# A change to a kernel

A Trainium2 kernel in raw Bass for eight cores. Each change is traced through the code before it is run; then its result is given, and at the end why.

## The inputs

From the reference program:

~~~python
kernel_name = 'mk_conv_preact_d1_conv_nchw96_1f175a'
_drawn_inputs = setup_inputs
def setup_inputs(seed: int = 0):
    np.random.seed(seed)
    _w = jnp.asarray
    def _rec_inputs():
        import jax
        import jax.numpy as jnp
        _gk = jax.random.key(seed)
        x = -0.0002221 + 1 * jax.random.normal(jax.random.fold_in(_gk, 1), (4, 96, 256, 256), jnp.float32)
        return x
    x = _rec_inputs()
    def _L0_conv_setup():
        import jax, jax.numpy as jnp
        import numpy as np
        from jax import lax
        DIM = 96
        HID = int(DIM * 2.0)
        C2 = HID * 2
        P = 8
        B, H, W = (4, 256, 256)
        def _dwconv(x, w):
            return lax.conv_general_dilated(x, w, window_strides=(1, 1), padding='SAME', feature_group_count=x.shape[1], dimension_numbers=('NCHW', 'OIHW', 'NCHW'))
        key = jax.random.key(seed)
        ks = jax.random.split(key, 7)
        x = jax.random.normal(ks[0], (B, DIM, H, W), dtype=jnp.float32)
        w_in = jax.random.normal(ks[1], (C2, DIM), dtype=jnp.float32) * (1.0 / np.sqrt(DIM))
        w_dw = jax.random.normal(ks[2], (C2, 1, 3, 3), dtype=jnp.float32) * (1.0 / 3.0)
        w_dw3 = jax.random.normal(ks[3], (HID, 1, 3, 3), dtype=jnp.float32) * (1.0 / 3.0)
        w_dw5 = jax.random.normal(ks[4], (HID, 1, 5, 5), dtype=jnp.float32) * (1.0 / 5.0)
        fft_filt = jnp.ones((C2, 1, 1, P, P // 2 + 1), dtype=jnp.float32)
        w_out = jax.random.normal(ks[5], (DIM, HID), dtype=jnp.float32) * (1.0 / np.sqrt(HID))
        return {'x': x, 'w_in': w_in, 'w_dw': w_dw, 'w_dw3': w_dw3, 'w_dw5': w_dw5, 'fft_filt': fft_filt, 'w_out': w_out}
    _L0_conv_all = _L0_conv_setup()
    _L0_conv_in = {k: v for k, v in _L0_conv_all.items() if k in ('w_in', 'w_dw', 'w_dw3', 'w_dw5', 'fft_filt', 'w_out', )}
    del _L0_conv_all
    return {
        "x": x,
        "L0_conv_w_in": _L0_conv_in["w_in"],
        "L0_conv_w_dw": _L0_conv_in["w_dw"],
        "L0_conv_w_dw3": _L0_conv_in["w_dw3"],
        "L0_conv_w_dw5": _L0_conv_in["w_dw5"],
        "L0_conv_fft_filt": _L0_conv_in["fft_filt"],
        "L0_conv_w_out": _L0_conv_in["w_out"],
    }
def setup_inputs(seed=0):
    import zlib
    import numpy as np
    out = dict(_drawn_inputs(seed))
    spreads = {'L0_conv_fft_filt': (1.0, 0.2)}
    factors = {}
    for name, (base, spread) in spreads.items():
        noise = np.random.default_rng([zlib.crc32(name.encode()), seed]).standard_normal(out[name].shape)
        drawn = base * np.exp(spread * noise) if base else spread * noise
        out[name] = jnp.asarray(drawn.astype(out[name].dtype))
    for name, factor in factors.items():
        out[name] = (out[name] * factor).astype(out[name].dtype)
    return out
~~~

## The kernel

This version passes the check below. Parts that the changes do not touch are left out, as marked.

~~~python
from contextlib import ExitStack
import concourse.bass as bass
from concourse import mybir
F32 = mybir.dt.float32
F32R = mybir.dt.float32r
ALU = mybir.AluOpType
AF = mybir.ActivationFunctionType
B, DIM, H, W = 4, 96, 256, 256
NCORES = 2 * B
HID = 2 * DIM
C2 = 2 * HID
CT = C2 // 128
HALF = H // 2
P8 = 8
F64 = P8 * P8
NR = HALF // P8 + 1
NM = W // P8
NPATCH = NR * NM
NT = HALF // P8
NJ = W // 16 + 1
OFF = 3
TILES = NT * NJ
ABOVE = ((2, 1), (2, 0))
BESIDE = ((0, 3), (0, 4), (2, 1), (2, 0))
KFEAT = 99
GROUP_P, GROUP_Q = range(0, 63), range(63, KFEAT)
NROW, NSIDE, NTOP = 14 * P8, 4 * P8, 48
SIDE = P8 + NSIDE
WIDE = 68
PIECE = 4
PIECES = (NROW + NSIDE + NTOP) // PIECE
SINGLE = PIECES - NTOP // 2 // PIECE
BLOCKS = SINGLE + 2 * (PIECES - SINGLE)
CHUNK = 96
COLUMNS = tuple(range(0, NM, 2)) + tuple(range(1, NM, 2))
OWN = NM * NT
KEPT = TILES - NT
GROW = 128 * KEPT + NTOP * NM
EPS = 1e-5
def wait(eng, sem, value):
    if value > 0:
        eng.wait_ge(sem, value)
def dram(tensor, offset, dims):
    return bass.AP(tensor.tensor, offset, dims)
def view(ap, start, dims):
    return bass.AP(ap.tensor, ap.offset + start, [list(ap.ap[0])] + dims)
def stage_spectra(nc, io, keep):
    STEP = 1024
    NSTEP = (H - NR * P8) * W // STEP
    GP = 16
    GROUPS = NPATCH // 2 // GP
    UNIT = 8
    UNITS = NPATCH // 2 // UNIT
    X_RING, P_RING = 7, 4
    PART = NR * P8 / H
    with ExitStack() as ctx:
        sb = lambda name, shape, dt=F32: ctx.enter_context(nc.sbuf_tensor(name, shape, dt))
        sem = lambda name: ctx.enter_context(nc.semaphore(name))
        ps = ctx.enter_context(nc.psum_tensor("psA", [128, 8, 512], F32))
        U_RING = 3
        MEAN, VAR, BIAS, FEAT = 6, 7, 6, 6
        FILT_AT = ((FEAT, 2 * HID), (FEAT, 2 * HID + F64), (FEAT + 1, 2 * HID))
        xhat, w_parts = keep["xhat"], keep["w_parts"]
        xs = sb("xs", [DIM, X_RING, STEP])
        xp = sb("xp", [128, P_RING, GP, DIM])
        stats_rest = sb("stats_rest", [DIM, NSTEP * STEP // 512, 6])
        stats_wave = sb("stats_wave", [DIM, UNITS, 6])
        squares = sb("squares", [DIM, 2 * UNIT, F64 - 1])
        power_act = sb("power_act", [DIM, UNITS // 2])
        stats_zero = sb("stats_zero", [DIM, 2, 6])
# ... lines 71 to 74 left out
        power_odd = sb("power_odd", [DIM, 1])[:]
        w_in = sb("w_in", [DIM, C2])
        w_scaled = sb("w_scaled", [DIM, C2])
        group = sb("group", [DIM, DIM])
        mix = sb("mix", [40, F64])
        filt = sb("filt", [40, C2])
        sel3, sel5 = sb("sel3", [81, 2, 128]), sb("sel5", [75, 3, 2, 128])
        q3 = sb("q3", [81, 2, HID])
        q5 = sb("q5", [75, 2, 3, HID])
        dft = sb("dft", [128, 128])
        dft_in = sem("dft_in")
        params = sem("params")
        x_in = [sem(f"x_in{k}") for k in range(X_RING)]
        xp_in = [sem(f"xp_in{k}") for k in range(P_RING)]
        x_used, zero_used = sem("x_used"), sem("zero_used")
        waves_used = [sem("waves_used_dve"), sem("waves_used_act")]
        products = sem("products")
        feat_ps, feat_high, feat_low, feat_sb = sem("feat_ps"), sem("feat_high"), sem("feat_low"), sem("feat_sb")
        spectra, kept = sem("spectra"), sem("kept")
        channel, g_mean, g_in, g_var = sem("channel"), sem("g_mean"), sem("g_in"), sem("g_var")
        var_eps, root, shifts, bias_ps = sem("var_eps"), sem("root"), sem("shifts"), sem("bias_ps")
        vchain = sem("vchain")
        block = ctx.enter_context(nc.Block())
        PARAMS = 11
        @block.sync
        def _(sp):
            def load_patches(g):
                wait(sp, spectra, (g - P_RING + 1) * (GP // UNIT))
                sp.dma_start(xp[:, g % P_RING], io["x_patches"][:, g * GP:(g + 1) * GP]).then_inc(xp_in[g % P_RING], 16)
            sp.dma_start(dft[:], io["dft"]).then_inc(dft_in, 16)
            for g in range(P_RING - 1):
                load_patches(g)
            for dst, src in ((q3[:, 0], io["q3a"]), (q3[:, 1], io["q3b"]), (q5[:, 0], io["q5a"]), (q5[:, 1], io["q5b"]),
                             (sel3[:], io["sel3"]), (sel5[:], io["sel5"]), (mix[:], io["mix"]), (filt[:], io["filt"]),
                             (w_in[:], io["w_in"]), (group[:], io["group"]),
                             (xhat[DIM:DIM + 1].rearrange("p f n -> p (f n)"), io["bias_row"])):
                sp.dma_start(dst, src).then_inc(params, 16)
            for g in range(P_RING - 1, GROUPS):
                load_patches(g)
        @block.vector
        def _(v):
            def chain(ins):
                chain.n += 1
                ins.then_inc(vchain, 1)
                v.wait_ge(vchain, chain.n)
            chain.n = 0
            def rest(n):
                v.wait_ge(x_in[n % X_RING], 16 * (n // X_RING + 1))
                for j in range(STEP // 512):
                    ins = v.bn_stats(stats_rest[:, n * (STEP // 512) + j, :], xs[:, n % X_RING, j * 512:(j + 1) * 512])
                ins.then_inc(x_used, 1)
            def waves(u):
                v.wait_ge(kept, u + 1)
                for h in range(2):
                    ins = v.bn_stats(stats_wave[:, u + h, :],
                                     ps[0:DIM, 2 * (u % U_RING) + h].rearrange("p (n f) -> p n f", f=F64)[:, :, 1:])
                ins.then_inc(waves_used[0], 1)
            def zero_frequency(h):
                v.wait_ge(kept, (h + 1) * UNITS // 2)
                v.bn_stats(stats_zero[:, h, :], xhat[0:DIM, 0, h * NPATCH // 2:(h + 1) * NPATCH // 2]).then_inc(zero_used, 1)
            v.memset(part[:], PART)
            for n in range(GROUPS):
                for u in range(n * GP // UNIT, (n + 1) * GP // UNIT):
                    if u % 2 == 0:
                        waves(u)
                    if u < NSTEP:
                        rest(u)
                    if u == NSTEP:
                        v.wait_ge(x_used, NSTEP)
                        v.bn_aggr(mv[:, 0], stats_rest[:].rearrange("p a b -> p (a b)"))
                    if u == UNITS // 2 + 1:
                        zero_frequency(0)
                if n == 8:
                    for h in range(2):
                        v.wait_ge(feat_high, h + 1)
                        v.tensor_tensor(keep["feat"][1][:, h].rearrange("p t s -> p s t"), ps[:, FEAT + h, 0:2 * HID].rearrange("p (s t) -> p s t", s=2),
                                        keep["feat"][0][:, h].bitcast(F32).rearrange("p t s -> p s t"), ALU.subtract).then_inc(feat_low, 1)
                if n == 2:
                    v.wait_ge(params, 16 * PARAMS)
                    v.tensor_tensor(q3[:, 0], q3[:, 0], q3[:, 1], ALU.mult).then_inc(products, 1)
                    v.tensor_tensor(q5[:, 0], q5[:, 0], q5[:, 1], ALU.mult).then_inc(products, 1)
            zero_frequency(1)
            v.wait_ge(waves_used[0], UNITS // 2)
            v.wait_ge(waves_used[1], UNITS // 2)
            v.bn_aggr(mv[:, 1], stats_wave[:].rearrange("p a b -> p (a b)"))
            v.tensor_reduce(power_odd, power_act[:], mybir.AxisListType.X, ALU.add)
            v.wait_ge(zero_used, 2)
            chain(v.bn_aggr(mv[:, 2], stats_zero[:].rearrange("p a b -> p (a b)")))
            (mean_rest, var_rest), (mean_wave, var_wave), (mean_zero, var_zero) = ((mv[:, k, 0:1], mv[:, k, 1:2]) for k in range(3))
            v.scalar_tensor_tensor(gap, mean_zero, 1 / P8, mean_rest, ALU.mult, ALU.subtract)
            v.scalar_tensor_tensor(power, mean_wave, mean_wave, var_wave, ALU.mult, ALU.add)
            chain(v.scalar_tensor_tensor(var_p, power_odd, (F64 - 1) / 2 / (UNITS // 2 * 2 * UNIT * (F64 - 1)), var_zero, ALU.mult, ALU.add))
            v.scalar_tensor_tensor(mean, gap, PART, mean_rest, ALU.mult, ALU.add).then_inc(channel, 1)
            v.scalar_tensor_tensor(spread, gap, gap, part[:], ALU.mult, ALU.mult)
            chain(v.scalar_tensor_tensor(var_p, power, (F64 - 1) / 2, var_p, ALU.mult, ALU.add))
            chain(v.tensor_scalar(spread, spread, var_rest, 1 - PART, ALU.add, ALU.mult))
            chain(v.scalar_tensor_tensor(var, var_p, PART / F64, spread, ALU.mult, ALU.add))
            v.wait_ge(channel, 1)
            v.wait_ge(g_mean, 1)
            chain(v.tensor_tensor(dev, mean, ps[0:DIM, MEAN, 0:1], ALU.subtract))
            v.scalar_tensor_tensor(vin, dev, dev, var, ALU.mult, ALU.add).then_inc(g_in, 1)
            v.wait_ge(g_var, 1)
            v.tensor_scalar(ve, ps[0:DIM, VAR, 0:1], EPS, None, ALU.add).then_inc(var_eps, 1)
            v.wait_ge(root, 1)
            chain(v.reciprocal(r, sd))
            v.wait_ge(var_eps, 1)
            chain(v.scalar_tensor_tensor(step, r, r, ve, ALU.mult, ALU.mult))
            chain(v.tensor_scalar(step, step, -0.5, 1.5, ALU.mult, ALU.add))
            chain(v.tensor_tensor(scale, r, step, ALU.mult))
            v.scalar_tensor_tensor(shift, ps[0:DIM, MEAN, 0:1], -float(P8), scale, ALU.mult, ALU.mult).then_inc(shifts, 1)
            chain(v.tensor_scalar(w_scaled[:], w_in[:], scale, None, ALU.mult))
            chain(v.tensor_copy(w_parts[0][0:DIM], w_scaled[:]))
            v.tensor_tensor(w_parts[1][0:DIM], w_scaled[:], w_parts[0][0:DIM].bitcast(F32), ALU.subtract)
            v.wait_ge(bias_ps, 1)
            chain(v.tensor_copy(w_parts[0][DIM:DIM + 1], ps[0:1, BIAS, 0:C2]))
            v.tensor_tensor(w_parts[1][DIM:DIM + 1], ps[0:1, BIAS, 0:C2], w_parts[0][DIM:DIM + 1].bitcast(F32), ALU.subtract)
        @block.tensor
        def _(pe):
            pe.wait_ge(dft_in, 16)
            for u in range(UNITS):
                g, at = divmod(u * UNIT, GP)
                if at == 0:
                    pe.wait_ge(xp_in[g % P_RING], 16 * (g // P_RING + 1))
                wait(pe, kept, u - U_RING + 1)
                wait(pe, waves_used[(u - U_RING) % 2], (u - U_RING) // 2 + 1)
                for n in range(UNIT):
                    ins = pe.matmul(ps[0:DIM, 2 * (u % U_RING) + n // 4, n % 4 * 128:(n % 4 + 1) * 128], xp[:, g % P_RING, at + n], dft[:],
                                    start=True, stop=True)
                ins.then_inc(spectra, 1)
                if u == 10:
                    pe.wait_ge(products, 2)
                    for h in range(2):
                        pe.matmul(ps[:, FEAT + h, 0:HID], sel3[:, h], q3[:, 0], start=True, stop=True)
                        for k in range(3):
                            pe.matmul(ps[:, FEAT + h, HID:2 * HID], sel5[:, k, h], q5[:, 0, k], start=(k == 0), stop=(k == 2))
                    for ct, (bank, at) in enumerate(FILT_AT):
                        ins = pe.matmul(ps[:, bank, at:at + F64], filt[:, ct * 128:(ct + 1) * 128], mix[:], start=True, stop=True)
                    ins.then_inc(feat_ps, 1)
            pe.wait_ge(feat_sb, 1)
            pe.wait_ge(feat_low, 2)
            pe.wait_ge(channel, 1)
            pe.matmul(ps[0:DIM, MEAN, 0:1], group[:], mean, start=True, stop=True).then_inc(g_mean, 1)
            pe.wait_ge(g_in, 1)
            pe.matmul(ps[0:DIM, VAR, 0:1], group[:], vin, start=True, stop=True).then_inc(g_var, 1)
            pe.wait_ge(shifts, 1)
            pe.matmul(ps[0:1, BIAS, 0:C2], shift, w_in[:], start=True, stop=True).then_inc(bias_ps, 1)
        @block.scalar
        def _(act):
            def load_rest(n):
                wait(act, x_used, n - X_RING + 1)
                act.dma_start(xs[:, n % X_RING], io["x_rest"][:, n * STEP:(n + 1) * STEP]).then_inc(x_in[n % X_RING], 16)
            for n in range(X_RING - 2):
                load_rest(n)
            for u in range(UNITS):
                if u + X_RING - 2 < NSTEP:
                    load_rest(u + X_RING - 2)
                act.wait_ge(spectra, u + 1)
                first = 2 * (u % U_RING)
                act.copy(xhat[0:DIM, :, 2 * UNIT * u:2 * UNIT * (u + 1)],
                         ps[0:DIM, first:first + 2].rearrange("p b (n f) -> p f (b n)", f=F64)).then_inc(kept, 1)
                if u % 2:
                    wait(act, waves_used[1], u // 2)
                    act.activation(squares[:], view(ps[0:DIM, first], 1, [[F64, 2 * UNIT], [1, F64 - 1]]), AF.Square,
                                   accum_out=power_act[:, u // 2:u // 2 + 1]).then_inc(waves_used[1], 1)
                if u == 14:
                    act.wait_ge(feat_ps, 1)
                    for h in range(2):
                        act.copy(keep["feat"][0][:, h].rearrange("p t s -> p s t"),
                                 ps[:, FEAT + h, 0:2 * HID].rearrange("p (s t) -> p s t", s=2)).then_inc(feat_high, 1)
                    for ct, (bank, at) in enumerate(FILT_AT):
                        ins = act.copy(keep["filt"][:, ct], ps[:, bank, at:at + F64])
                    ins.then_inc(feat_sb, 1)
            act.wait_ge(var_eps, 1)
            act.activation(sd, ve, AF.Sqrt).then_inc(root, 1)
def stage_mix(nc, keep, scratch):
    FQ = 2
    STEPS = F64 // FQ
    HALVES = NPATCH // 2
    X_RING, Y_RING = 4, 6
    AHEAD = 2
    UNITS = 4
    PASSES = ((0, 0), (1, 0), (0, 1))
    with ExitStack() as ctx:
        sb = lambda name, shape, dt=F32: ctx.enter_context(nc.sbuf_tensor(name, shape, dt))
        sem = lambda name: ctx.enter_context(nc.semaphore(name))
        ps = ctx.enter_context(nc.psum_tensor("psB", [128, 8, 512], F32))
        xhat, w_parts = keep["xhat"], keep["w_parts"]
        xt = [sb(f"xt{k}", [DIM + 1, X_RING, FQ, NPATCH], F32R) for k in ("_high", "_low")]
        y = sb("y", [128, Y_RING, FQ, NPATCH])
        high_set, low_set, mixed = sem("high_set"), sem("low_set"), sem("mixed")
        copied = [sem("copied_dve"), sem("copied_act")]
        stored = [sem(f"y_stored{k}") for k in range(Y_RING)]
        block = ctx.enter_context(nc.Block())
        def copy_unit(eng, scaled, n):
            slot = n // FQ % Y_RING
            wait(eng, stored[slot], all_stored(slot, n // FQ // Y_RING))
            eng.wait_ge(mixed, n + 1)
            bank = 2 * (n % UNITS)
            filt = keep["filt"][:, n // FQ % CT, n // (CT * FQ) * FQ + n % FQ:][:, 0:1]
            scaled(y[:, slot, n % FQ].rearrange("p (h n) -> p h n", h=2), ps[:, bank:bank + 2, 0:HALVES], filt).then_inc(copied[n % 2], 1)
        runs = [[(max(ct * 128, s * HID), min((ct + 1) * 128, (s + 1) * HID), s) for s in range(2)] for ct in range(CT)]
        runs = [[run for run in group if run[0] < run[1]] for group in runs]
        def all_stored(slot, times):
            return 16 * times * len(runs[slot % CT])
        @block.sync
        def _(sp):
            for n in range(STEPS * CT):
                step, ct = divmod(n, CT)
                for k in range(2):
                    sp.wait_ge(copied[k], n + 1)
                for first, last, s in runs[ct]:
                    sp.dma_start(dram(scratch["y"], (((first - s * HID) * F64 + step * FQ) * 2 + s) * NPATCH,
                                      [[F64 * 2 * NPATCH, last - first], [2 * NPATCH, FQ], [1, NPATCH]]),
                                 y[first - ct * 128:last - ct * 128, n % Y_RING]).then_inc(stored[n % Y_RING], 16)
            for k in range(Y_RING):
                sp.wait_ge(stored[k], all_stored(k, STEPS * CT // Y_RING))
        @block.scalar
        def _(act):
            def high(h):
                wait(act, mixed, (h - X_RING + 1) * CT * FQ)
                act.copy(xt[0][:, h % X_RING], xhat[:, h * FQ:(h + 1) * FQ]).then_inc(high_set, 1)
            for h in range(AHEAD):
                high(h)
            for h in range(STEPS):
                for ct in range(CT):
                    copy_unit(act, lambda out, p, filt: act.activation(out, p, AF.Copy, scale=filt), (h * CT + ct) * FQ + 1)
                    if ct == 0 and h + AHEAD < STEPS:
                        high(h + AHEAD)
        @block.vector
        def _(v):
            def low(h):
                v.wait_ge(high_set, h + 1)
                v.tensor_tensor(xt[1][:, h % X_RING], xhat[:, h * FQ:(h + 1) * FQ], xt[0][:, h % X_RING].bitcast(F32), ALU.subtract).then_inc(low_set, 1)
            for h in range(AHEAD):
                low(h)
            for h in range(STEPS):
                for ct in range(CT):
                    copy_unit(v, lambda out, p, filt: v.tensor_scalar(out, p, filt, None, ALU.mult), (h * CT + ct) * FQ)
                    if ct == 1 and h + AHEAD < STEPS:
                        low(h + AHEAD)
        @block.tensor
        def _(pe):
            for n in range(STEPS * CT * FQ):
                h, ct, f = n // (CT * FQ), n // FQ % CT, n % FQ
                pe.wait_ge(low_set, h + 1)
                wait(pe, copied[n % 2], (n - UNITS) // 2 + 1)
                for i, (wk, xk) in enumerate(PASSES):
                    for half in range(2):
                        ins = pe.matmul(ps[:, 2 * (n % UNITS) + half, 0:HALVES], w_parts[wk][:, ct * 128:(ct + 1) * 128],
                                        xt[xk][:, h % X_RING, f, half * HALVES:(half + 1) * HALVES], start=(i == 0), stop=(i == 2))
                ins.then_inc(mixed, 1)
def stage_conv(nc, io, keep, scratch):
    PASSES = ((0, 0), (1, 0), (0, 1))
    D_RING, H_RING, L_RING = 5, 3, 3
    C_RING = 2 * L_RING
    AHEAD = 2
    SMALL_RING = 3
    B_RING = 4
    MAKE_RING = 4
    O_RING = 3
    G_RING = 3
    TOPS = 4
    ROW, LEAD = 24, 8
    MAT = (4 * ROW + LEAD) * P8
    with ExitStack() as ctx:
        sb = lambda name, shape, dt=F32: ctx.enter_context(nc.sbuf_tensor(name, shape, dt))
        sem = lambda name: ctx.enter_context(nc.semaphore(name))
        ps = ctx.enter_context(nc.psum_tensor("psC", [128, 8, 512], F32))
        OUT, TOP = (0, O_RING), 6
# ... lines 344 to 355 left out
        TOP_AT, SIDE_AT = G_RING * TILES, G_RING * TILES + 2 * TOPS * NTOP
# ... lines 357 to 373 left out
        CLEARS = 4
        block = ctx.enter_context(nc.Block())
        def user(n):
            chunk, k = divmod(n, BLOCKS)
            return chunk * PIECES + min(k, SINGLE + (k - SINGLE) // 2)
        def keep_piece(eng, copy, n):
            k = n % PIECES
            eng.wait_ge(made_ps, n + 1)
            for store, first, size in ((m_row, 0, NROW), (m_side, NROW, NSIDE), (m_top, NROW + NSIDE, NTOP)):
                if first <= k * PIECE < first + size:
                    own_at = k * PIECE - first
                    out = store[:, :, own_at:own_at + PIECE]
            copy(out, view(ps[:], n % MAKE_RING * 1024, [[1, 2 * CHUNK], [256, PIECE]])).then_inc(made[n % 2], 1)
        def own_patches(t):
            return view(d[:, t % D_RING], 0, [[NPATCH, 2], [NR, NM], [1, NT]])
        def split(y, slot):
            return y[:, slot].rearrange("p s (m r) -> p s m r", r=NT)
        def top_part(t, s):
            return view(ps[s * NM:(s + 1) * NM, TOP + t // TOPS % 2], s * NTOP, [[2 * NTOP, TOPS], [1, NTOP]])
        def own_rows(p):
            at = 2 * p % CHUNK
            return m_row[:, 2 * at:2 * at + 4]
        def padded(m, p):
            return view(m[:, p % 2], LEAD * P8, [[ROW * P8, 4], [1, NROW]])
        @block.sync
        def _(sp):
            def load(t):
                wait(sp, low_set, t - D_RING + 1)
                wait(sp, small_in, t - D_RING + 1)
                for par in range(2):
                    sp.dma_start(d[par * F64:(par + 1) * F64, t % D_RING].rearrange("p s n -> p (s n)")[:, 0:2 * NPATCH - 1],
                                 dram(scratch["y"], t * F64 * 2 * NPATCH + par, [[2 * NPATCH, F64], [1, 2 * NPATCH - 1]])).then_inc(d_in[t % D_RING], 16)
            def store(t):
                sp.wait_ge(gated, t + 1)
                left = OFF * P8
                sp.dma_start(dram(scratch["g"], t * GROW, [[KEPT, left], [1, KEPT]]), gt[0:left, t % G_RING, 0:KEPT]).then_inc(g_out[t % G_RING], 16)
                sp.dma_start(dram(scratch["g"], t * GROW + left * KEPT, [[KEPT, 128 - left], [1, KEPT]]),
                             gt[left:128, t % G_RING, NT:TILES]).then_inc(g_out[t % G_RING], 16)
                if t % TOPS == TOPS - 1:
                    sp.wait_ge(top_gated, t // TOPS + 1)
                    sp.dma_start(dram(scratch["g"], (t - TOPS + 1) * GROW + 128 * KEPT, [[NTOP, NM], [GROW, TOPS], [1, NTOP]]),
                                 gt_top[:, t // TOPS % 2]).then_inc(top_out, 16)
            def load_basis(n):
                if n % BLOCKS == 0:
                    for k in range(G_RING):
                        wait(sp, g_out[k], 32 * (n // BLOCKS * CHUNK // G_RING))
                    wait(sp, top_out, 16 * (n // BLOCKS * CHUNK // TOPS))
                wait(sp, basis_cast, n - B_RING + 1)
                sp.dma_start(basis[:, n % B_RING], io["basis"][n % BLOCKS]).then_inc(basis_in[n % B_RING], 16)
            for n in range(B_RING):
                load_basis(n)
            for t in range(D_RING):
                load(t)
            for n in range(B_RING, BLOCKS):
                load_basis(n)
            for t in range(HID):
                if t % CHUNK and t + D_RING < HID:
                    load(t + D_RING)
                if t:
                    store(t - 1)
                if t % CHUNK == 0:
                    for k in range(BLOCKS if t else 0):
                        load_basis(t // CHUNK * BLOCKS + k)
                    load(t + D_RING)
            store(HID - 1)
            for k in range(G_RING):
                sp.wait_ge(g_out[k], 32 * (HID // G_RING))
            sp.wait_ge(top_out, 16 * (HID // TOPS))
        @block.tensor
        def _(pe):
            def make(n):
                wait(pe, made[n % 2], (n - MAKE_RING) // 2 + 1)
                chunk, k = divmod(n, PIECES)
                groups = (0, 1) if k >= SINGLE else (1,) if NROW <= k * PIECE < NROW + NSIDE else (0,)
                block = chunk * BLOCKS + k + max(0, k - SINGLE)
                for h in groups:
                    pe.wait_ge(basis_cast, block + 1)
                    for c in range(PIECE):
                        for part in range(2):
                            first, last = h == groups[0] and part == 0 and c % 2 == 0, h == groups[-1] and part == 1
                            ins = pe.matmul(view(ps[:], n % MAKE_RING * 1024 + c * 256, [[1, 2 * CHUNK]]), cast[:, block % C_RING, c],
                                            keep["feat"][part][:, h, chunk * CHUNK:(chunk + 1) * CHUNK].rearrange("p t s -> p (t s)"),
                                            start=first, stop=last, skip_group_check=True)
                    block += 1
                ins.then_inc(made_ps, 1)
            def tiles(t, s):
                ch = 2 * (t % 2) + s
                out = ps[:, OUT[s] + t % O_RING, 0:TILES]
                parts = (y_high[:, t % H_RING, s], y_low[:, t % L_RING, s])
                for q, j in enumerate((1, 1, 0)):
                    start = (ch * ROW + 8 * q) * P8
                    for i, (mk, yk) in enumerate(PASSES):
                        pe.matmul(out[:, j * NT:(j + NJ - 1) * NT], mat[mk][:, t // 2 % 2, start:start + 128],
                                  parts[yk][:, q % 2 * (NJ - 1) * NT:(q % 2 + 1) * (NJ - 1) * NT],
                                  start=(q == 0 and i == 0), stop=False, skip_group_check=True)
            def side(t, s):
                out = ps[:, OUT[s] + t % O_RING, 0:TILES]
                at = (2 * (t % 2) + s) * (WIDE - P8)
                pe.matmul(view(out[0:WIDE], 0, [[(NJ - 1) * NT, 2], [1, NT]]), side_pad[:, t // 2 % 2, at:at + WIDE],
                          d_side[:, t % SMALL_RING, s], start=False, stop=True, skip_group_check=True).then_inc(prod[s], 1)
            def top(t):
                at, slot = t % TOPS * 2 * NTOP, 2 * (t % CHUNK)
                return pe.matmul(ps[0:3 * NM, TOP + t // TOPS % 2, at:at + 2 * NTOP], d_top[:, t % SMALL_RING].rearrange("p s m -> p (s m)"),
                                 m_top[:, slot:slot + 2].rearrange("p s c -> p (s c)"), start=True, stop=True)
            for t in range(HID):
                if t % CHUNK == 0:
                    wait(pe, gated, t)
                    wait(pe, top_gated, t // TOPS)
                    for k in range(PIECES):
                        make(t // CHUNK * PIECES + k)
                    pe.wait_ge(clear, CLEARS)
                pe.wait_ge(mat_low, t // 2 + 1)
                pe.wait_ge(low_set, t + 1)
                pe.wait_ge(small_in, t + 1)
                wait(pe, gelu_set, t - O_RING + 1)
                tiles(t, 0)
                wait(pe, gated, t - O_RING + 1)
                tiles(t, 1)
                pe.wait_ge(side_set, t // 2 + 1)
                side(t, 0)
                side(t, 1)
                wait(pe, top_gated, t // TOPS - 1)
                top(t).then_inc(top_done, 1)
        @block.scalar
        def _(act):
            def high(t):
                act.wait_ge(d_in[t % D_RING], 32 * (t // D_RING + 1))
                wait(act, prod[1], t - H_RING + 1)
                act.copy(split(y_high, t % H_RING), own_patches(t)).then_inc(high_set, 1)
            def matrices(p):
                act.wait_ge(made[0], (2 * p // CHUNK + 1) * PIECES // 2)
                wait(act, prod[1], 2 * (p - 1))
                act.copy(padded(mat[0], p), own_rows(p)).then_inc(mat_high, 1)
            def gelu(t):
                act.wait_ge(prod[0], t + 1)
                wait(act, g_out[t % G_RING], 32 * (t // G_RING))
                act.activation(gt[:, t % G_RING], ps[:, OUT[0] + t % O_RING, 0:TILES], AF.Gelu).then_inc(gelu_set, 1)
                if t % TOPS == TOPS - 1:
                    act.wait_ge(top_done, t + 1)
                    wait(act, top_out, 16 * (t // TOPS - 1))
                    act.activation(gt_top[:, t // TOPS % 2], top_part(t, 0), AF.Gelu).then_inc(top_gelu, 1)
            act.wait_ge(clear, CLEARS)
            for t in range(AHEAD):
                high(t)
            for t in range(HID):
                if t % CHUNK == 0:
                    for k in range(1, PIECES, 2):
                        keep_piece(act, act.copy, t // CHUNK * PIECES + k)
                    matrices(t // 2)
                if t + AHEAD < HID:
                    high(t + AHEAD)
                if t % 2 == 0 and (t + 2) % CHUNK:
                    matrices(t // 2 + 1)
                gelu(t)
        @block.vector
        def _(v):
            def low(t):
                v.wait_ge(high_set, t + 1)
                wait(v, prod[1], t - L_RING + 1)
                v.tensor_tensor(split(y_low, t % L_RING), own_patches(t), split(y_high, t % H_RING).bitcast(F32), ALU.subtract).then_inc(low_set, 1)
            def matrices(p):
                v.wait_ge(mat_high, p + 1)
                v.tensor_tensor(padded(mat[1], p), own_rows(p), padded(mat[0], p).bitcast(F32), ALU.subtract).then_inc(mat_low, 1)
            def gate(t):
                v.wait_ge(prod[1], t + 1)
                v.wait_ge(gelu_set, t + 1)
                v.scalar_tensor_tensor(gt[:, t % G_RING], ps[:, OUT[1] + t % O_RING, 0:TILES], 0.0, gt[:, t % G_RING], ALU.max, ALU.mult).then_inc(gated, 1)
                if t % TOPS == TOPS - 1:
                    v.wait_ge(top_gelu, t // TOPS + 1)
                    v.scalar_tensor_tensor(gt_top[:, t // TOPS % 2], top_part(t, 1), 0.0, gt_top[:, t // TOPS % 2],
                                           ALU.max, ALU.mult).then_inc(top_gated, 1)
            for t in range(HID):
                if t % CHUNK == 0:
                    for k in range(0, PIECES, 2):
                        keep_piece(v, v.tensor_copy, t // CHUNK * PIECES + k)
                    v.wait_ge(made_ps, (t // CHUNK + 1) * PIECES)
                    low(t)
                    matrices(t // 2)
                    low(t + 1)
                if t % CHUNK + AHEAD < CHUNK:
                    low(t + AHEAD)
                if t % 2 == 0 and (t + 2) % CHUNK:
                    matrices(t // 2 + 1)
                gate(t)
        @block.gpsimd
        def _(pool):
            for k in range(2):
                pool.memset(mat[k][:].bitcast(F32), 0.0).then_inc(clear, 1)
            pool.memset(side_pad[:], 0.0).then_inc(clear, 1)
            pool.memset(d_top[:, :, 2], 0.0).then_inc(clear, 1)
            pool.wait_ge(clear, CLEARS)
            for t in range(HID):
                if t % CHUNK == 0:
                    wait(pool, prod[1], t)
                    for n in range(t // CHUNK * BLOCKS, (t // CHUNK + 1) * BLOCKS):
                        pool.wait_ge(basis_in[n % B_RING], 16 * (n // B_RING + 1))
                        wait(pool, made_ps, user(n - C_RING) + 1)
                        pool.tensor_copy(cast[:, n % C_RING], basis[:, n % B_RING]).then_inc(basis_cast, 1)
                    pool.wait_ge(made[0], (t // CHUNK + 1) * PIECES // 2)
                    pool.wait_ge(made[1], (t // CHUNK + 1) * PIECES // 2)
                if t % 2 == 0:
                    wait(pool, prod[1], t - 2)
                    at = 2 * (t % CHUNK)
                    pool.tensor_copy(view(side_pad[:, t // 2 % 2], P8, [[WIDE - P8, 4], [1, NSIDE]]), m_side[:, at:at + 4]).then_inc(side_set, 1)
                pool.wait_ge(d_in[t % D_RING], 32 * (t // D_RING + 1))
                wait(pool, top_done, t - SMALL_RING + 1)
                own, k = d[:, t % D_RING], t % SMALL_RING
                pool.tensor_copy(d_side[:, k], view(own, 0, [[NPATCH, 2], [(NM - 1) * NR, 2], [1, NT]])).then_inc(side_in, 1)
                pool.wait_ge(side_in, t + 1)
                pool.tensor_copy(d_top[0:64, k, 0:2], own[0:64, :, 0:NR * (NM - 1) + 1:NR])
                first = lambda m: NR * m - 1
                pool.tensor_copy(d_top[64:128, k, 0:2, 0:NM // 2], own[64:128, :, first(NM // 2):first(NM):NR])
                pool.tensor_copy(d_top[64:128, k, 0:2, NM // 2:NM - 1], own[64:128, :, first(1):first(NM // 2):NR])
                pool.tensor_copy(d_top[64:128, k, 0:2, NM - 1:NM], own[0:64, :, 0:1]).then_inc(small_in, 1)
                pool.wait_ge(small_in, t + 1)
def stage_out(nc, io, keep, scratch):
    STEP = 1024
    RING, P_RING = 6, 4
    spans = [(at, min(STEP, GROW - at)) for at in range(0, GROW, STEP)]
    with ExitStack() as ctx:
        sb = lambda name, shape: ctx.enter_context(nc.sbuf_tensor(name, shape, F32))
        sem = lambda name: ctx.enter_context(nc.semaphore(name))
        ps = ctx.enter_context(nc.psum_tensor("psD", [128, P_RING, STEP], F32))
# ... lines 597 to 604 left out
        block = ctx.enter_context(nc.Block())
        @block.sync
        def _(sp):
            sp.dma_start(w_out[:], io["w_out"]).then_inc(w_out_in, 16)
            for n, (at, size) in enumerate(spans):
                k = n % RING
                wait(sp, summed, n - RING + 1)
                sp.dma_start(g[:, k, :, 0:size], dram(scratch["g"], at, [[GROW, DIM], [DIM * GROW, 2], [1, size]])).then_inc(g_in[k], 16)
                wait(sp, out_st[k], 16 * (n // RING))
                sp.dma_start(xr[:, k, 0:size], io["x_tiles"][:, at:at + size]).then_inc(x_in[k], 16)
        @block.scalar
        def _(act):
            def rectify(n):
                act.wait_ge(g_in[n % RING], 16 * (n // RING + 1))
                part = g[:, n % RING, :, 0:spans[n][1]]
                act.activation(part, part, AF.Relu).then_inc(rectified, 1)
            rectify(0)
            for n, (at, size) in enumerate(spans):
                if n + 1 < len(spans):
                    rectify(n + 1)
                act.wait_ge(added, n + 1)
                act.dma_start(io["out"][:, at:at + size], xr[:, n % RING, 0:size]).then_inc(out_st[n % RING], 16)
            for k in range(RING):
                act.wait_ge(out_st[k], 16 * len(range(k, len(spans), RING)))
        @block.tensor
        def _(pe):
            pe.wait_ge(w_out_in, 16)
            for n, (at, size) in enumerate(spans):
                pe.wait_ge(rectified, n + 1)
                wait(pe, added, n - P_RING + 1)
                for c in range(0, size, 512):
                    for kt in range(2):
                        ins = pe.matmul(ps[0:DIM, n % P_RING, c:c + 512], w_out[:, kt], g[:, n % RING, kt, c:c + 512], start=(kt == 0), stop=(kt == 1))
                ins.then_inc(summed, 1)
        @block.vector
        def _(v):
            for n, (at, size) in enumerate(spans):
                v.wait_ge(summed, n + 1)
                v.wait_ge(x_in[n % RING], 16 * (n // RING + 1))
                part = xr[:, n % RING, 0:size]
                v.tensor_tensor(part, ps[0:DIM, n % P_RING, 0:size], part, ALU.add).then_inc(added, 1)
def build(nc, io):
    with ExitStack() as ctx:
        sb = lambda name, shape: ctx.enter_context(nc.sbuf_tensor(name, shape, F32))
        keep = {"feat": [ctx.enter_context(nc.sbuf_tensor(f"feat{k}", [128, 2, HID, 2], F32R)) for k in ("_high", "_low")]}
        scratch = {
            "y": nc.dram_tensor("y_d", [HID, F64 * 2 * NPATCH], F32).ap(),
            "g": nc.dram_tensor("g_d", [HID, GROW], F32).ap(),
        }
        with ExitStack() as early:
            keep["filt"] = early.enter_context(nc.sbuf_tensor("filt_f", [128, CT, F64], F32))
            keep["xhat"] = early.enter_context(nc.sbuf_tensor("xhat", [DIM + 1, F64, NPATCH], F32))
            keep["w_parts"] = [early.enter_context(nc.sbuf_tensor(f"w{k}", [DIM + 1, C2], F32R)) for k in ("_high", "_low")]
# ... lines 658 to 698 left out
def feature_basis(waves):
    import numpy as np
    taps = np.zeros((KFEAT, NROW + NSIDE + NTOP, 2, P8, P8))
    beside = {(W - 1, W - 1): 0, (W - 2, W - 1): 1, (0, 0): 2, (1, 0): 3}
    def put(col, r, i, j, d, e, above=None, side=None):
        if 0 <= d < 7 and 0 <= e < 7:
            taps[d * 7 + e, col, r, i, j] += 1
            if above is not None:
                taps[49 + 7 * above + e, col, r, i, j] -= 1
            if side is not None:
                taps[63 + 7 * side + d, col, r, i, j] -= 1
            if above is not None and side is not None:
                taps[91 + 4 * above + side, col, r, i, j] += 1
    for r, i, j in np.ndindex(2, P8, P8):
        for p in range(P8):
            for n in range(14):
                put((13 - n) * P8 + p, r, i, j, P8 * r + i - p, j - n + 6)
            for k, side in enumerate((3, 2, 0, 1)):
                if j == (0 if side > 1 else P8 - 1) and 0 <= P8 * r + i - p < 7:
                    taps[63 + 7 * side + P8 * r + i - p, NROW + k * P8 + p, r, i, j] -= 1
        for p in range(OFF):
            above = p if i == 0 and p < 2 else None
            for c in range(P8):
                put(NROW + NSIDE + p * P8 + c, r, i, j, i - p + OFF, P8 * r + j - c, above)
                out, at = (W - 5 + c, W - P8 + j) if c < 5 else (c - 5, j)
                if (c < 5) == (r == 0):
                    put(NROW + NSIDE + 24 + p * P8 + c, r, i, j, i - p + OFF, at - out + OFF, above, beside.get((out, at)))
    by_wave = np.einsum("kcrx,fx->kcrf", taps.reshape(KFEAT, -1, 2, F64), waves).reshape(KFEAT, PIECES, PIECE, 128)
    own = stacked(by_wave.transpose(1, 2, 3, 0)).transpose(3, 0, 4, 1, 2)
    side = slice(NROW // PIECE, (NROW + NSIDE) // PIECE)
    corner = own[:, SINGLE:].transpose(1, 0, 2, 3, 4).reshape(-1, 128, PIECE, 128)
    return np.concatenate([own[0, :side.start], own[1, side], own[0, side.stop:SINGLE], corner])
def stacked(a):
    import numpy as np
    high = np.array(a, np.float32)
    bits = high.view(np.uint32)
    bits += 0x7ff + (bits >> 12 & 1)
    bits &= 0xfffff000
    out = np.zeros(a.shape[:-1] + (2, 128))
    for h, group in enumerate((GROUP_P, GROUP_Q)):
        out[..., h, 0:len(group)] = high[..., group.start:group.stop]
        out[..., h, 64:64 + len(group)] = (a - high)[..., group.start:group.stop]
    return out
def feature_rows(a):
    import numpy as np
    out = np.zeros(a.shape[:-1] + (2, 128), np.float32)
    for h, group in enumerate((GROUP_P, GROUP_Q)):
        for at in (0, 64):
            out[..., h, at:at + len(group)] = a[..., group.start:group.stop]
    return out
def constants():
    import numpy as np
    waves, take = frequencies()
    sum3, sum5 = feature_sums()
    values = {
        "group": np.kron(np.eye(DIM // 3), np.full((3, 3), 1 / 3)),
        "dft": np.kron(np.eye(2), waves.T),
        "mix": take.T,
        "sel3": feature_rows(sum3),
        "sel5": feature_rows(sum5.reshape(3, 75, KFEAT).transpose(1, 0, 2)),
        "basis": feature_basis(waves),
        "bias_row": np.concatenate([np.ones((1, NPATCH)), np.zeros((1, (F64 - 1) * NPATCH))], 1),
    }
    return {k: np.ascontiguousarray(v, dtype=np.float32) for k, v in values.items()}
def tile_order(img):
    import numpy as np
    left = 16 - OFF
    wide = np.concatenate([img[:, :, W - left:], img, img[:, :, :OFF]], 2)
    tiles = wide[:, OFF:OFF + HALF].reshape(DIM, NT, P8, NJ, 16)[..., ::-1].transpose(0, 4, 2, 3, 1)
    tiles = np.concatenate([tiles[:, :OFF, :, :-1], tiles[:, OFF:, :, 1:]], 1).reshape(DIM, -1)
    right = wide[:, :OFF, 16:].reshape(DIM, OFF, NM, P8).transpose(0, 1, 3, 2)[..., COLUMNS].reshape(DIM, -1)
    corner = np.concatenate([img[:, :, W - 5:], img[:, :, :OFF]], 2)
    corner = np.repeat(corner[:, :OFF].reshape(DIM, OFF * P8, 1), NM, 2).reshape(DIM, -1)
    top = np.concatenate([right, corner], 1).reshape(DIM, NTOP, NM).transpose(0, 2, 1).reshape(DIM, -1)
    return np.ascontiguousarray(np.concatenate([tiles, top], 1))
def image_order(out):
    import numpy as np
    kept = out[:, :128 * KEPT].reshape(DIM, 16, P8, NJ - 1, NT)
    tiles = np.zeros((DIM, 16, P8, NJ, NT), out.dtype)
    tiles[:, :OFF, :, :-1], tiles[:, OFF:, :, 1:] = kept[:, :OFF], kept[:, OFF:]
    tiles = tiles[:, ::-1].transpose(0, 4, 2, 3, 1).reshape(DIM, HALF, NJ * 16)[:, :, 16 - OFF:W + 16 - OFF]
    top = out[:, 128 * KEPT:].reshape(DIM, NM, NTOP).transpose(0, 2, 1).reshape(DIM, 2, OFF, P8, NM)
    rows = top[:, 0][..., np.argsort(COLUMNS)].transpose(0, 1, 3, 2).reshape(DIM, OFF, W)
    rows = np.concatenate([rows[:, :, :W - P8], top[:, 1, :, :, NM - 1]], 2)
    rows = np.concatenate([rows[:, :, W - OFF:], rows[:, :, :W - OFF]], 2)
    return np.concatenate([rows, tiles[:, :HALF - OFF]], 1)
def core_arrays(core, x, w_in, w_dw, w_dw3, w_dw5, filt, w_out):
    import numpy as np
    img, lower = x[core // 2], core % 2
# ... lines 788 to 794 left out
    arrays = {
        "x_rest": img[:, NR * P8:].reshape(DIM, -1),
        "x_patches": patches.reshape(NPATCH // 2, 128, DIM).transpose(1, 0, 2),
        "x_tiles": tile_order(img),
        "w_in": w_in.T,
        "w_out": w_out.T.reshape(2, DIM, DIM).transpose(1, 0, 2),
        "filt": filt.reshape(C2, 40).T,
# ... lines 802 to 805 left out
def kernel(x, L0_conv_w_in, L0_conv_w_dw, L0_conv_w_dw3, L0_conv_w_dw5, L0_conv_fft_filt, L0_conv_w_out):
# ... lines 807 to 813 left out
    io = {k[3:]: nc.dram_tensor(k, v.shape, F32, kind="ExternalInput").ap() for k, v in maps[0].items()}
    io["out"] = nc.dram_tensor("out_0", (DIM, GROW), F32, kind="ExternalOutput").ap()
# ... lines 816 to 826 left out
~~~

## The check

Each version is built for the chip and then run in the instruction-level simulator with its race detector on. The run must end, and the outputs must be finite and agree with the reference within bounds. A version can fail by a data race, a semaphore race, a deadlock, NaN or inf, wrong values, a read of memory that it has not written, or a refusal by the build. The simulator fills memory that was never written with NaN and refuses most reads of bytes that still belong to an earlier tile.

## Change 1, to the kernel above

~~~diff
--- before.py
+++ after.py
@@ -95,21 +95,20 @@
         var_eps, root, shifts, bias_ps = sem("var_eps"), sem("root"), sem("shifts"), sem("bias_ps")
         vchain = sem("vchain")
         block = ctx.enter_context(nc.Block())
-        PARAMS = 11
+        PARAMS = 10
         @block.sync
         def _(sp):
             def load_patches(g):
                 wait(sp, spectra, (g - P_RING + 1) * (GP // UNIT))
                 sp.dma_start(xp[:, g % P_RING], io["x_patches"][:, g * GP:(g + 1) * GP]).then_inc(xp_in[g % P_RING], 16)
             sp.dma_start(dft[:], io["dft"]).then_inc(dft_in, 16)
-            for g in range(P_RING - 1):
+            for g in range(6):
                 load_patches(g)
             for dst, src in ((q3[:, 0], io["q3a"]), (q3[:, 1], io["q3b"]), (q5[:, 0], io["q5a"]), (q5[:, 1], io["q5b"]),
                              (sel3[:], io["sel3"]), (sel5[:], io["sel5"]), (mix[:], io["mix"]), (filt[:], io["filt"]),
-                             (w_in[:], io["w_in"]), (group[:], io["group"]),
-                             (xhat[DIM:DIM + 1].rearrange("p f n -> p (f n)"), io["bias_row"])):
+                             (w_in[:], io["w_in"]), (group[:], io["group"])):
                 sp.dma_start(dst, src).then_inc(params, 16)
-            for g in range(P_RING - 1, GROUPS):
+            for g in range(6, GROUPS):
                 load_patches(g)
         @block.vector
         def _(v):
@@ -144,12 +143,12 @@
                         v.bn_aggr(mv[:, 0], stats_rest[:].rearrange("p a b -> p (a b)"))
                     if u == UNITS // 2 + 1:
                         zero_frequency(0)
-                if n == 8:
+                if n == 14:
                     for h in range(2):
                         v.wait_ge(feat_high, h + 1)
                         v.tensor_tensor(keep["feat"][1][:, h].rearrange("p t s -> p s t"), ps[:, FEAT + h, 0:2 * HID].rearrange("p (s t) -> p s t", s=2),
                                         keep["feat"][0][:, h].bitcast(F32).rearrange("p t s -> p s t"), ALU.subtract).then_inc(feat_low, 1)
-                if n == 2:
+                if n == 8:
                     v.wait_ge(params, 16 * PARAMS)
                     v.tensor_tensor(q3[:, 0], q3[:, 0], q3[:, 1], ALU.mult).then_inc(products, 1)
                     v.tensor_tensor(q5[:, 0], q5[:, 0], q5[:, 1], ALU.mult).then_inc(products, 1)
@@ -188,6 +187,10 @@
             v.wait_ge(bias_ps, 1)
             chain(v.tensor_copy(w_parts[0][DIM:DIM + 1], ps[0:1, BIAS, 0:C2]))
             v.tensor_tensor(w_parts[1][DIM:DIM + 1], ps[0:1, BIAS, 0:C2], w_parts[0][DIM:DIM + 1].bitcast(F32), ALU.subtract)
+        @block.gpsimd
+        def _(pool):
+            pool.memset(xhat[DIM:DIM + 1, 0], 1.0)
+            pool.memset(xhat[DIM:DIM + 1, 1:], 0.0)
         @block.tensor
         def _(pe):
             pe.wait_ge(dft_in, 16)
@@ -201,7 +204,7 @@
                     ins = pe.matmul(ps[0:DIM, 2 * (u % U_RING) + n // 4, n % 4 * 128:(n % 4 + 1) * 128], xp[:, g % P_RING, at + n], dft[:],
                                     start=True, stop=True)
                 ins.then_inc(spectra, 1)
-                if u == 10:
+                if u == 20:
                     pe.wait_ge(products, 2)
                     for h in range(2):
                         pe.matmul(ps[:, FEAT + h, 0:HID], sel3[:, h], q3[:, 0], start=True, stop=True)
@@ -221,6 +224,8 @@
         @block.scalar
         def _(act):
             def load_rest(n):
+                if n == 2:
+                    act.wait_ge(xp_in[0], 16)
                 wait(act, x_used, n - X_RING + 1)
                 act.dma_start(xs[:, n % X_RING], io["x_rest"][:, n * STEP:(n + 1) * STEP]).then_inc(x_in[n % X_RING], 16)
             for n in range(X_RING - 2):
@@ -236,7 +241,7 @@
                     wait(act, waves_used[1], u // 2)
                     act.activation(squares[:], view(ps[0:DIM, first], 1, [[F64, 2 * UNIT], [1, F64 - 1]]), AF.Square,
                                    accum_out=power_act[:, u // 2:u // 2 + 1]).then_inc(waves_used[1], 1)
-                if u == 14:
+                if u == 24:
                     act.wait_ge(feat_ps, 1)
                     for h in range(2):
                         act.copy(keep["feat"][0][:, h].rearrange("p t s -> p s t"),
@@ -422,9 +427,11 @@
                 sp.dma_start(basis[:, n % B_RING], io["basis"][n % BLOCKS]).then_inc(basis_in[n % B_RING], 16)
             for n in range(B_RING):
                 load_basis(n)
+            for n in range(B_RING, BLOCKS - 8):
+                load_basis(n)
             for t in range(D_RING):
                 load(t)
-            for n in range(B_RING, BLOCKS):
+            for n in range(BLOCKS - 8, BLOCKS):
                 load_basis(n)
             for t in range(HID):
                 if t % CHUNK and t + D_RING < HID:
@@ -757,7 +764,6 @@
         "sel3": feature_rows(sum3),
         "sel5": feature_rows(sum5.reshape(3, 75, KFEAT).transpose(1, 0, 2)),
         "basis": feature_basis(waves),
-        "bias_row": np.concatenate([np.ones((1, NPATCH)), np.zeros((1, (F64 - 1) * NPATCH))], 1),
     }
     return {k: np.ascontiguousarray(v, dtype=np.float32) for k, v in values.items()}
 def tile_order(img):
~~~

### Trace

1. The hunks, in order.
 a. stage_spectra: `PARAMS` goes from 11 to 10. The patch preload becomes `range(6)`, and the later loop starts at 6. The `bias_row` DMA into xhat row 96 is dropped.
 b. Vector: the `feat_low` block moves from n == 8 to n == 14, and the `products` block from n == 2 to n == 8. These touch PSUM banks 6 and 7, q3 and q5.
 c. A new gpsimd block holds two memsets of xhat partition 96.
 d. PE: the feature matmuls move from u == 10 to u == 20.
 e. ACT: `load_rest(2)` first waits `xp_in[0]` >= 16.
 f. ACT: the feature copies move from u == 14 to u == 24.
 g. stage_conv, SP queue: basis loads 4 to BLOCKS-9 move ahead of `load(0..4)`; the last eight stay after them.
 h. constants: `bias_row` is removed.

2. Constants: NR = 17, NM = 32, NPATCH = 544. UNITS = 272/8 = 34, GROUPS = 17, NSTEP = 120*256/1024 = 30. PIECES = 192/4 = 48, SINGLE = 48 - 6 = 42, BLOCKS = 42 + 12 = 54.

3. Hunk a. The remaining tuple is q3 twice, q5 twice, sel3, sel5, mix, filt, w_in and group: ten DMAs, so 160 matches `16 * PARAMS`. `load_patches(4)` refills slot 0 after `spectra` >= 2, when units 0 and 1 have read it. `load_patches(5)` waits for 4.
 Can these waits hold back the parameters for ever? PE units 0 to 3 need `dft_in`, `xp_in[0]`, `xp_in[1]`, `kept` >= 1 and `waves_used[0]` >= 1. The ACT copy of unit 0 and `waves(0)` supply the last two, and neither needs a parameter. Load 6 waits `spectra` >= 6, and load 16 waits 26. No cycle.

4. Hunks b, d and f as a ring. PE at u == 20 waits `products` >= 2. Vector reaches that block at n == 8 after `waves(16)`, which needs `kept` >= 17, and after `rest(17)`. PE has issued units 0 to 20 by then, and no vector step up to there needs a later unit.
 ACT at u == 24 waits `feat_ps`, raised by PE after unit 20. Vector at n == 14 waits `feat_high`, raised by ACT at u == 24. These close without a cycle.

5. Could vector's read of bank 6 collide with ACT's filter copies, which also read banks 6 and 7 after `feat_high`? The Trainium skill's PSUM page counts even two reads of one bank and quadrant as a collision. At n == 14 vector has already passed `waves(28)`, which executes `v.wait_ge(kept, u + 1)` with 29. That ACT copy is behind the u == 24 block on ACT's queue, which the skill gives as strict FIFO, so the filter copies are over. The units use banks 0 to 5 only. Closed by that `kept` wait.

6. Hunk c. Row 96 of xhat gets 1.0 in frequency 0 and 0.0 in 1 to 63, the values that `bias_row` carried. The two memsets are disjoint, and they are fp32 in SBUF, which GpSimd may write. ACT writes `xhat[0:DIM...]` and `zero_frequency` reads `xhat[0:DIM, 0...]`, so nothing in this stage touches partition 96. The first reader is stage_mix's `act.copy(xt[0]...)`, in a later Block. The boundary between Blocks must order it, as it must order vector's last `w_parts[1]` write, which raises no semaphore.

7. Hunk e. Can `act.wait_ge(xp_in[0], 16)` be met by group 4's increments in place of group 0's? Group 4 is issued after `spectra` >= 2, and PE produced those units only after its own wait for `xp_in[0]` >= 16. Group 0 has supplied the full 16 before group 4 can start. SP issues group 0 without any wait, so ACT is released.

8. Hunk g, SP side. The new order is `load_basis(0..3)`, `load_basis(4..45)`, `load(0..4)`, `load_basis(46..53)`. Each basis load runs `wait(sp, basis_cast, n - B_RING + 1)`, so n = 4 needs 1, n = 15 needs 12 and n = 45 needs 42. `load(0)`, the first source of `d_in[0]`, now sits behind `basis_cast` >= 42. Can 42 casts happen before any `d` data is in?

9. The pool side. After the clears, cast n waits `basis_in` and `made_ps` >= user(n - 6) + 1. Casts 0 to 5 get a non-positive value and do not wait. Cast 6 needs 1, cast 10 needs 5, cast 11 needs 6, and cast 41 needs 36.

10. The PE side. At t = 0 it runs `make(0)`, `make(1)` and so on, each with `wait(pe, made[n % 2], (n - MAKE_RING) // 2 + 1)`. Makes 0 to 3 do not wait. `make(4)` needs `made[0]` >= 1. `make(5)` needs `made[1]` >= (5 - 4)//2 + 1 = 1.

11. Who raises these? Vector begins t = 0 with `keep_piece(v, v.tensor_copy, ...)` for even k, so `made[0]` rises after `made_ps` >= 1. `made[1]` comes only from ACT's `keep_piece(act, act.copy, ...)` for odd k, inside `for t in range(HID)`. Ahead of that loop ACT runs `act.wait_ge(clear, CLEARS)` and `for t in range(AHEAD): high(t)`. `high(0)` starts with `act.wait_ge(d_in[t % D_RING], 32 * (t // D_RING + 1))`, that is `d_in[0]` >= 32.

12. Following it through: ACT is held in `high(0)`, so `made[1]` stays 0. PE completes makes 0 to 4 (`made_ps` = 5) and stops at `make(5)`. Pool completes casts 0 to 10 (`basis_cast` = 11) and stops at cast 11, which needs `made_ps` >= 6. SP loads n = 14 (needs 11) and stops at n = 15 (needs 12). `load(0)` is never issued, so `d_in[0]` stays 0.
 The cycle is SP on `basis_cast`, pool on `made_ps`, PE on `made[1]`, ACT on `d_in[0]`, and `d_in[0]` on SP.

13. Is there an escape? `d_in` is incremented only in SP's `load`. Vector does keep_piece 0, 2 and 4, then waits for `made_ps` >= 7. The diff leaves ACT's prologue of `high(0)` and `high(1)` in place. The old order issued `load(0..4)` after only four basis loads, and their `low_set` and `small_in` waits are non-positive, so `high(0)` could finish. No schedule avoids the new cycle, since every wait concerned has a fixed value.

14. Hunk h removes a constant whose only printed reader was the dropped DMA. How io is filled is partly left out and is not needed here.

15. Weighing: the stage_spectra changes close on their waits, and the pool memset is ordered by the Block boundary. The basis reorder in stage_conv gives a five-part wait cycle, certain on every schedule, before any output is written. The forecast is that the run stops in stage_conv with SP at basis load 15 and ACT at `high(0)`.

Verdict before the run: it deadlocks (chance of passing: 3 in 100).

### Result

The version deadlocked.

~~~text
DeadlockException: Deadlock detected!
simulate(): machine quiescent with 5 timeline(s) still parked — deadlock:
  Core 0: PE waits for ACT, ACT waits for SP, SP waits for PL, PL waits for PE.
  Core 0: PE is stuck at I-5120 (EventSemaphore, just before kernel.py:461): made_act (Sem157) is 0 and must be >= 1. ACT I-11512 (TensorCopy, kernel.py:391) would add 1, but comes 5 instructions after I-11507, where ACT is stuck; 47 more instructions would add to it.
  Core 0: ACT is stuck at I-11507 (EventSemaphore, just before kernel.py:509): d_in0 (Sem146) is 0 and must be >= 32. SP I-3510 (DMACopy, kernel.py:409) would add 16, but comes 62 instructions after I-3448, where SP is stuck; 77 more instructions would add to it.
  Core 0: SP is stuck at I-3448 (EventSemaphore, just before kernel.py:427): basis_cast (Sem144) is 11 and must be >= 12. PL I-14750 (TensorCopy, kernel.py:578) would add 1, but comes 1 instruction after I-14749, where PL is stuck; 96 more instructions would add to it.
  Core 0: PL is stuck at I-14749 (EventSemaphore, just before kernel.py:578): made_ps (Sem155) is 5 and must be >= 6. PE I-5129 (Matmult, kernel.py:461) would add 1, but comes 9 instructions after I-5120, where PE is stuck; 90 more instructions would add to it.
  Core 0: DVE is stuck at I-13185 (EventSemaphore, just before kernel.py:391): made_ps (Sem155) is 5 and must be >= 7. PE I-5129 (Matmult, kernel.py:461) would add 1, but comes 9 instructions after I-5120, where PE is stuck; 90 more instructions would add to it.
~~~

## Trying a fix

Steps 8 to 12 found this cycle: `basis_cast` 11 of 12, `made_ps` 5 of 6, `made_act` 0 of 1, `d_in0` 0 of 32. A repair must let ACT drain odd pieces before waiting for `d_in`; moving its two early `high` calls keeps the new basis order.

~~~diff
--- before.py
+++ after.py
@@ -521,10 +521,11 @@
                     act.activation(gt_top[:, t // TOPS % 2], top_part(t, 0), AF.Gelu).then_inc(top_gelu, 1)
             act.wait_ge(clear, CLEARS)
-            for t in range(AHEAD):
-                high(t)
             for t in range(HID):
                 if t % CHUNK == 0:
                     for k in range(1, PIECES, 2):
                         keep_piece(act, act.copy, t // CHUNK * PIECES + k)
+                    if t == 0:
+                        for first in range(AHEAD):
+                            high(first)
                     matrices(t // 2)
                 if t + AHEAD < HID:
~~~

ACT can raise `made[1]` without `d_in`, so makes and casts reach the 42 that `load(0)` sits behind. Those five loads wait for nothing further, and the last eight basis loads follow. Vector needs `high_set` only after its even pieces, so no new cycle closes. `y_high` is written later; a left-out alias is unlikely, since `high(96)` already precedes the second chunk's pieces. A later race or value fault from the change remains possible. Chance of passing: 91 in 100.

The patched version passed the check.

The run confirms that the cycle is gone and that no race or wrong value follows; the patched version was not run on a chip. The patch cures the fault and keeps the change whole. It gives up the early start of `high(0)` and `high(1)` before the odd pieces. "A repair must let ACT drain" is too strong: issuing `load(0)` and `load(1)` before basis load 15 would also do. The alias forecast guessed at left-out lines.

## Why change 1 failed

The rule is in the code: each queue runs in order and every threshold is fixed, so a DMA must not be queued behind a ring load whose wait needs, directly or through other engines, a step that some engine takes only after that DMA. Before the change, `load(0..4)` stood right after four basis loads, none of which waits for a cast.

A chip would hang too: the Trainium skill's hang page lists unsatisfiable semaphore waits as a cause.

The trace in hindsight. The forecast of the deadlock was right, and step 12 decided it. Step 4 is false in "PE has issued units 0 to 20 by then": `kept` >= 17 guarantees units 0 to 16 only; its finding of no cycle still stands. Step 15's "a five-part wait cycle" has one part too many: step 12's last part, `d_in[0]` on SP, is no wait of its own, and four waits, on SP, Pool, PE and ACT, form the cycle. The patched version keeps the changes to stage_spectra, so its pass answers steps 3 to 7 under the checker. That includes step 6, where the order across Blocks rested on `build`, which is partly left out.

To carry over. When loads that wait on a ring are moved ahead of other DMAs on one queue, check that no engine whose progress those loads need, directly or through other engines, first waits in its own program for a DMA now queued behind them. Check an engine's prologue as well as its loop.
